# A change to a kernel

A Trainium2 kernel in raw Bass. Each change is traced through the code before it is run; then its result is given, and at the end why.

## The inputs

The reference program's inputs, by name, type and shape:

~~~text
x: float32 [3125, 128]
src: int32 [53125]
dst: int32 [53125]
edge_attr_32: float32 [53125, 32]
L0_gnn_W: float32 [128, 128]
L0_gnn_att: float32 [256]
L0_gnn_bias: float32 [128]
L1_gnn_Wq: float32 [128, 128]
L1_gnn_bq: float32 [128]
L1_gnn_Wk: float32 [128, 128]
L1_gnn_bk: float32 [128]
L1_gnn_Wv: float32 [128, 128]
L1_gnn_bv: float32 [128]
L1_gnn_We: float32 [32, 8]
L1_gnn_be: float32 [8]
L1_gnn_Wo: float32 [128, 128]
L1_gnn_bo: float32 [128]
L1_gnn_gamma: float32 [128]
L1_gnn_beta: float32 [128]
~~~

## The kernel

This version passes the check below. Parts that the changes do not touch are left out, as marked.

~~~python
from contextlib import ExitStack
import concourse.bass as bass
from concourse import mybir
F32 = mybir.dt.float32
BF16 = mybir.dt.bfloat16
I32 = mybir.dt.int32
ALU = mybir.AluOpType
ACT = mybir.ActivationFunctionType
AX = mybir.AxisListType
NODES, EDGES, F, ED, H = 3125, 53125, 128, 32, 8
DH = F // H
P = 128
BN = 125
BLOCKS = NODES // BN
TILES = -(-EDGES // P)
FULL = EDGES // P
REST = EDGES - FULL * P
GV = P // H
GROUPS = -(-(TILES + BLOCKS - 1) // GV)
VISITS = GROUPS * GV
UNROLL = 3
QV = 4
VP = 112
VK = VISITS // VP
GK = VP // GV
SLOT = DH + 2
W0 = F + H
W1 = 2 * F
ROW = 2 * P + 2
ATTR_C = 16
PAD_DST = 4000
BIG = float(2 ** 100)
# ... lines 33 to 39 stand in the diff
def gnn_kernel(nc, x, src, dst, edge_attr, w0, att, bias0, wq, bq, wk, bk, wv, bv, we, be, wo, bo, gamma,
               beta, out):
    ctx = ExitStack()
    def sb(name, shape, dt=F32):
        return ctx.enter_context(nc.sbuf_tensor(name, shape, dt))
    def sem(name):
        return ctx.enter_context(nc.semaphore(name))
    def wait(eng, s, value):
        if not isinstance(value, int) or value > 0:
            if isinstance(s, Signal):
                eng.wait_ge(s.s, s.base + value)
            else:
                eng.wait_ge(s, value)
    with ctx:
        edge_rows = nc.dram_tensor("edge_rows", (TILES + 1, ROW), I32, kind="Internal").ap()
        bias_rows = nc.dram_tensor("bias_rows", (TILES + 1, P * H), F32, kind="Internal").ap()
        attr_tail = nc.dram_tensor("attr_tail", (GROUPS * ATTR_C, ED), F32, kind="Internal").ap()
        table0 = nc.dram_tensor("table0", (NODES, W0), F32, kind="Internal").ap()
        table1 = nc.dram_tensor("table1", (NODES, W1), F32, kind="Internal").ap()
        xs = sb("xs", [BN, BLOCKS, F])
        hn = sb("hn", [BN, BLOCKS, F])
        h0b = sb("h0b", [P, VISITS * H])
        h0 = h0b[0:BN, 0:BLOCKS * W0].rearrange("p (b f) -> p b f", f=W0)
        ebias = h0b[:, 0:VISITS * H].rearrange("p (v h) -> p v h", h=H)
        nd = sb("nd", [BN, BLOCKS, 2 * H])
# ... lines 65 to 67 left out
        eb_nat = qe[:, 0:VISITS * H]
        q_sb = qe[0:BN, 0:BLOCKS * F].rearrange("p (b f) -> p b f", f=F)
        G = sb("G", [P, UNROLL, GV, W1])
        kv = G[0:BN, :, :, :].rearrange("p u v f -> p (u v f)")[:, 0:BLOCKS * W1].rearrange(
            "p (b f) -> p b f", f=W1)
        work = G[0:BN, :, :, :].rearrange("p u v f -> p (u v f)")[:, 0:BLOCKS * F].rearrange(
            "p (b f) -> p b f", f=F)
        work2 = G[0:BN, :, :, :].rearrange("p u v f -> p (u v f)")[:, BLOCKS * F:2 * BLOCKS * F].rearrange(
# ... lines 76 to 80 left out
        S = sb("S", [P, UNROLL, GV, BN])
        ST_ = sb("ST", [P, GV, P])
        ST = ST_[0:BN, :, :]
# ... lines 84 to 87 left out
        rows = sb("rows", [P, 2, VISITS])
        chain_pen = rows[0:H, :, :]
        offs = [rows[32 * k + 32:32 * k + 33, 0, :].bitcast(I32) for k in range(3)]
        def views(tensor, start, shapes):
            made, at = [], start
            for parts, shape, dt in shapes:
# ... lines 94 to 99 left out
                names = "abc"[:len(shape)]
                made.append(v.rearrange(f"p ({' '.join(names)}) -> p {' '.join(names)}", **dict(zip(names, shape)))
                            if len(shape) > 1 else v)
# ... lines 103 to 108 stand in the diff
        HT, Rep = views(ST_[:, :, :].rearrange("p v e -> p (v e)"), 0, (
            (P, (2, 3 * BN), F32), (VP, (GK, GV * H), F32)))
        nst_, rows_f = views(PV[:, :, :, :].rearrange("p v h k -> p (v h k)"), 0, (
            (BN, (6, BLOCKS * H), F32), (VP, (VK, ROW), F32)))
        nst = nst_.rearrange("p k (b h) -> p k b h", h=H)
        pen = sb("pen", [P, GROUPS, P + 1], BF16)
        pcur = sb("pcur", [P, UNROLL, P + 1], BF16)
        idx_all = sb("idx_all", [P, VISITS + UNROLL * GV], I32)
        idx_stage = sb("idx_stage", [P, UNROLL, GV], I32)
        lid = sb("lid", [P, VISITS])
        first_lid = sb("first_lid", [H, GROUPS])
# ... lines 120 to 126 left out
        D = sb("D", [H, UNROLL, 2, GV + 1])
# ... lines 128 to 161 left out
        Wqkv = sb("Wqkv", [P, 3 * F])
        Wo = sb("Wo", [P, F])
        WeBD = sb("WeBD", [P, QV, H])
        rowv = sb("rowv", [BN, 7, F])
        be_r = sb("be_r", [P, H])
        st = sb("st", [BN, 6, BLOCKS])
        bank = [ctx.enter_context(nc.psum_tensor(f"bank{i}", [P, 512], F32)) for i in range(8)]
        tp = bank[0:2]
        ex = bank[2:4]
        ms = bank[4:6]
        sT = bank[6]
        sm = bank[7]
        s_dst, s_x, s_w, s_pad, s_er, s_bz = (sem(n) for n in (
# ... lines 175 to 186 left out
        s_idx0 = sem("first_indices")
        s_watt, s_wps, s_wc = sem("att_blocks"), sem("weights_products"), sem("weights_ready")
        s_tab = [sem("table0_out"), sem("table1_out")]
# ... lines 190 to 197 stand in the diff
                         ps_ready=1, pT=1, pcols=1, pv_ready=4, mm_done=GV, acc_added=GV, df=2, r8_ready=1,
                         ohf_ready=1, al_mm=1, al_ready=1, rescaled=1, idx_staged=1, pcur_ready=1)
        loop_sem = {k: sem(k) for k in LOOP_SEMS}
        class Layer:
            def __init__(self, n):
                self.sem = {k: sem(f"{k}_{n}") for k in NODE_SEMS} | loop_sem
                self.base = {k: (n == 1) * GROUPS * v for k, v in LOOP_SEMS.items()}
            def __getitem__(self, k):
                return Signal(self.sem[k], self.base.get(k, 0))
        L = [Layer(0), Layer(1)]
        s_gath = [[sem(f"gathered_{u}_{j}") for j in range(GV // QV)] for u in range(UNROLL)]
        a_T, a_Te, a_mm, a_out = sem("attrT_ps"), sem("attrT"), sem("bias_mm"), sem("bias_sb")
        s_fin_on, s_fT, s_fTe, s_fo, s_fh = (sem(n) for n in ("mean_msgs", "msgsT_ps", "msgsT", "projected", "projected_used"))
        X1 = sem("x1_ready")
        NODE_SEMS = NODE_SEMS[:5]
        F_ = Layer("f")
        NPOOL = 16
# ... lines 215 to 220 stand in the diff
            with eng.Fori(1, (GROUPS - 1) // UNROLL) as i:
                for k in range(UNROLL):
                    step(UNROLL * i + (1 + k), (1 + k) % UNROLL, i + (1 + k) // UNROLL, True, True, True)
            for g in range(GROUPS, GROUPS + behind):
                step(g, g % UNROLL, g // UNROLL, False, g == GROUPS, True)
        @block.sync
        def _(sp):
# ... lines 228 to 245 left out
            sp.dma_start(xs[:, :, :], x.rearrange("(b p) f -> p b f", p=BN)).then_inc(s_x, 16)
            m = EDGES - 127 * TILES
            sp.dma_start(attr_tail[0:m, :], edge_attr[127 * TILES:EDGES, :]).then_inc(s_tail, 16)
# ... lines 249 to 252 left out
            sp.dma_start(bias_rows[TILES:TILES + 1, :], acc[0:1, :, :].rearrange("p b f -> p (b f)")[:, 0:P * H]).then_inc(s_bz, 16)
            table0_v = table0.rearrange("(b p) f -> p b f", p=BN)
            for n, (b0, nb) in enumerate(CHUNKS):
                wait(sp, L[0]["feat_out"], n + 1)
                sp.dma_start(table0_v[:, b0:b0 + nb, :], h0[:, b0:b0 + nb, :]).then_inc(s_tab[0], 16)
            sp.wait_ge(s_tail, 48)
            sp.wait_ge(s_penfree, -(-GROUPS // 3))
            def step(g, u, i, new, mid, old):
                wait(sp, a_T, g - UNROLL + 1)
                to = attr_in[:, u, :]
                for lo, hi in ((0, 112), (112, 127)):
                    sp.dma_start(to[lo:hi, :],
                                 bass.AP(tensor=edge_attr.tensor, offset=lo * TILES * ED + g * (ATTR_C * ED),
                                         ap=[[TILES * ED, hi - lo], [1, ATTR_C * ED]])).then_inc(s_attr[u], 16)
# ... lines 267 to 283 stand in the diff
            sp.wait_ge(s_er, 160)
            sp.wait_ge(s_bz, 16)
        @block.gpsimd
        def _(pool):
            n = [0]
            Rep4 = Rep.rearrange("p r (v h) -> p r v h", h=H)
            def then(ins):
                n[0] += 1
                ins.then_inc(s_pool, 1)
                pool.wait_ge(s_pool, n[0])
# ... lines 294 to 330 left out
            def gathers(n, table, w):
                s = L[n]
# ... lines 333 to 340 left out
                                bass.IndirectOffsetOnAxis(ap=idx_stage[:, u, v:v + 1], axis=0)
                            ).then_inc(s_gath[u][j], 16)
                run_groups(pool, step, behind=0)
# ... lines 344 to 359 stand in the diff
            for k in range(2):
                act.dma_start(attc[:, k:k + 1], att.rearrange("(t p a) -> t p a", p=P, a=1)[k]).then_inc(s_w, 16)
            for k, w in enumerate((wq, wk, wv)):
                act.dma_start(Wqkv[:, F * k:F * k + F], w).then_inc(s_w, 16)
            act.dma_start(Wo[:, :], wo).then_inc(s_w, 16)
            act.wait_ge(s_v, 5)
            for c in range(QV):
                act.dma_start(WeBD[ED * c:ED * c + ED, c, :], we).then_inc(s_w, 16)
            for k, b in enumerate((bias0, bq, bk, bv, bo, gamma, beta)):
                act.dma_start(rowv[:, k, :], b.rearrange("(a f) -> a f", a=1).to_broadcast([BN, F])).then_inc(s_w, 16)
            act.dma_start(be_r[:, :], be.rearrange("(a f) -> a f", a=1).to_broadcast([P, H])).then_inc(s_w, 16)
            act.wait_ge(s_vt, 2)
            act.activation(idx_all[:, 0:VISITS], tp[0][:, 0:VISITS], ACT.Copy).then_inc(s_vte, 1)
            act.activation(lid[:, :], tp[1][:, 0:VISITS], ACT.Copy).then_inc(s_vte, 1)
            act.wait_ge(s_vte, 2)
            act.activation(idx_stage[:, :, :].rearrange("p u v -> p (u v)"), idx_all[:, 0:UNROLL * GV], ACT.Copy).then_inc(s_idx0, 1)
            act.wait_ge(s_vt, 3)
            for k, w in enumerate((H * SLOT, F, 3 * 2 * H)):
                act.activation(offs[k], ex[0][0:1, 0:VISITS], ACT.Copy, scale=float(w)).then_inc(s_vte, 1)
            act.wait_ge(s_vt, 4)
            for k in range(2):
                to = chain_pen[:, k, :].rearrange("p (g v) -> p g v", v=GV)
                act.activation(to[:, :, ::-1] if k else to, bank[4 + k][0:H, 0:VISITS].rearrange("p (g v) -> p g v", v=GV),
# ... lines 383 to 412 stand in the diff
                wait(act, s_penfree, c - 1)
                act.activation(prod[:, c % 2, 0:ng * (P + 2)], ms[c % 2][:, 0:ng * (P + 2)], ACT.Copy,
                               scale=BIG).then_inc(s_pene, 1)
            def layer(n):
                s = L[n]
                pen_f = pen[:, :, :].rearrange("p g e -> p (g e)")
                def evac(g, j):
                    wait(act, s["t_done"], 4 * g + j + 1)
                    wait(act, s["expanded"], 4 * (g - 1) + j + 1)
                    act.activation((ST if n else ST_b)[:, QV * j:QV * j + QV, :],
                                   tp[j % 2][0:BN, :].rearrange("p (v e) -> p v e", v=QV), ACT.Copy).then_inc(s.sem["st_ready"], 1)
                def step(g, u, i, new, mid, old):
                    q = g - 1
                    k = 2 - n
                    if mid and n == 0:
                        wait(act, s["scoreT"], q + 1)
                        wait(act, s["dd_ready"], 2 * q)
                        act.activation(esT[:, :], sT[:, P:2 * P], ACT.Copy).then_inc(s.sem["esT_ready"], 1)
# ... lines 431 to 437 left out
                    if new:
                        if n == 0:
# ... lines 440 to 445 left out
                            act.activation(attrT[:, :], ex[1][:, :], ACT.Copy).then_inc(a_Te, 1)
# ... lines 447 to 450 left out
                    if new:
# ... lines 452 to 454 left out
                        act.activation(pcur[:, u, :], pen_f[:, bass.ds(g * (P + 1), P + 1)], ACT.Copy).then_inc(s.sem["pcur_ready"], 1)
                        for j in range(GV // QV):
                            act.wait_ge(s_gath[u][j], gathered(n, u, i))
                        act.activation(idx_stage[:, u, :], idx_all[:, bass.ds((g + UNROLL) * GV, GV)], ACT.Copy).then_inc(s.sem["idx_staged"], 1)
                    if mid:
                        wait(act, s["pT"], q + 1)
                        wait(act, s["mm_done"], GV * q)
                        act.activation(PV[:, :, :, DH:DH + k].rearrange("p v h k -> p (v h) k"),
                                       sT[:, 2 * P:(2 + k) * P].rearrange("p (k c) -> p c k", k=k), ACT.Copy).then_inc(s.sem["pcols"], 1)
                    if new and n == 0:
                        wait(act, a_mm, g + 1)
                        act.activation(eb_nat[:, bass.ds(g * (ATTR_C * H), ATTR_C * H)], sm[:, 256:256 + ATTR_C * H],
                                       ACT.Copy).then_inc(a_out, 1)
                run_groups(act, step)
            act.wait_ge(s_penfree, -(-GROUPS // 3))
# ... lines 470 to 487 stand in the diff
            t4 = TILES // QV
            pe.wait_ge(s_const, 2)
            pe.wait_ge(s_fl, 1)
            for w in range(2):
                for k in range(QV):
                    last = pe.matmul(bank[w][0:BLOCKS - 1, k:TILES:QV], FLB_[:, w * QV + k, :], ident[0:t4, 0:t4], start=True, stop=True)
            last.then_inc(s_flT, 1)
            pe.wait_ge(s_ge, 1)
            pe.matmul(bank[2][0:VP, 0:TILES], ones[0:BLOCKS - 1, 0:VP], ge[:, 1, :], start=True, stop=True).then_inc(s_diff, 1)
# ... lines 497 to 501 left out
            for k in range(VK):
                last = pe.transpose(tp[0][:, VP * k:VP * k + VP], rows_f[:, k, 0:P], iv)
            last.then_inc(s_vt, 1)
            pe.wait_ge(s_vlid, 1)
            for k in range(VK):
                last = pe.transpose(tp[1][:, VP * k:VP * k + VP], lid_v[:, k, :], iv)
            last.then_inc(s_vt, 1)
            for k in range(VK):
                last = pe.matmul(ex[0][0:1, VP * k:VP * k + VP], vstat[:, 5, k:k + 1], iv, start=True, stop=True)
            last.then_inc(s_vt, 1)
            for m in range(2):
                for k in range(VK):
                    last = pe.matmul(bank[4 + m][0:H, VP * k:VP * k + VP],
                                     chain_b[:, m, k, :], iv, start=True, stop=True)
            last.then_inc(s_vt, 1)
# ... lines 517 to 528 stand in the diff
                wait(pe, L[0]["feat_out"], n - 1)
                wait(pe, L[0]["feat_done"], n - 1)
                for k in range(nb):
                    last = pe.matmul(ex[n % 2][0:BN, k * (F + 2 * H):(k + 1) * (F + 2 * H)], HT[:, n % 2, k * BN:k * BN + BN],
                                     WA[:, :], start=True, stop=True)
                last.then_inc(L[0].sem["feat"], 1)
            pe.wait_ge(s_const, 3)
            pe.wait_ge(s_vte, 7)
            for c in range(-(-GROUPS // 3)):
                wait(pe, s_pene, c - 1)
                for g in range(3 * c, min(3 * c + 3, GROUPS)):
                    last = pe.matmul(ms[c % 2][:, (g % 3) * (P + 2):(g % 3 + 1) * (P + 2)],
                                     Rep[:, g % GK, :], rows_f[:, g // GK, P:ROW],
                                     start=True, stop=True)
                last.then_inc(s_pent, 1)
            def layer(n):
# ... lines 545 to 547 left out
                def one_hot_T(g, u, j):
                    wait(pe, s["S_ready"], 4 * g + j + 1)
                    wait(pe, s["st_ready"], 4 * g + j - 1)
                    for k in range(QV):
                        last = pe.transpose(tp[j % 2][0:BN, k * P:k * P + P], S[:, u, QV * j + k, :], ident[:, :])
                    last.then_inc(s.sem["t_done"], 1)
                def expand(g, j):
# ... lines 555 to 559 left out
                    for k in range(QV):
                        v = QV * j + k
                        off = pe.snap(regs[v], min_val=0, max_val=(BLOCKS - 1) * width)
                        if n:
                            last = pe.matmul(ex[j % 2][:, k * F:k * F + F], ST[:, v, :], nodes[:, bass.ds(off, F)], start=True, stop=True)
                            continue
                        for part in range(3):
                            last = pe.matmul(ex[0][:, v * 2 * H:(v + 1) * 2 * H], ST_b[:, v, :],
# ... lines 568 to 580 left out
                def step(g, u, i, new, mid, old):
# ... lines 582 to 609 left out
                    if mid:
# ... lines 611 to 615 left out
                        for k in range(2):
                            last = pe.matmul(sm[:, 64 + GV * k:64 + GV * k + GV], HselT[:, :, :].rearrange("p v h -> p (v h)"),
# ... lines 618 to 639 left out
                    if new and n == 0:
                        pe.wait_ge(s_attr[u], 48 * (i + 1))
                        wait(pe, a_Te, g)
                        for k in range(QV):
                            last = pe.transpose(ex[1][:, k * P:k * P + P], attr_in[:, u, k * P:k * P + P], ident[:, :])
                        last.then_inc(a_T, 1)
# ... lines 646 to 656 left out
                    if new and n == 0:
                        wait(pe, a_Te, g + 1)
                        wait(pe, a_out, g)
                        wait(pe, s["al_ready"], g)
                        for k in range(QV):
                            last = pe.matmul(sm[:, 256 + 32 * k:256 + 32 * k + 32], attrT[:, k * P:k * P + P],
                                             WeBD[:, :, :].rearrange("p c h -> p (c h)"), start=True, stop=True)
                        last.then_inc(a_mm, 1)
                run_groups(pe, step)
            pe.wait_ge(s_w, 19 * 16)
            wait(pe, L[0]["feat_done"], len(CHUNKS) + 1)
            layer(0)
            m = 0
            for n, (b0, nb) in enumerate(CHUNKS):
# ... lines 671 to 689 stand in the diff
                last.then_inc(s_fT, 1)
                pe.wait_ge(s_fTe, n + 1)
                wait(pe, s_fh, n - 1)
                for k in range(nb):
                    last = pe.matmul(ex[n % 2][0:BN, k * F:k * F + F], HT[:, n % 2, k * BN:k * BN + BN], Wo[:, :],
                                     start=True, stop=True)
                last.then_inc(s_fo, 1)
        @block.vector
        def _(ve):
            n_v = [0]
            def then(ins):
                n_v[0] += 1
                ins.then_inc(s_v, 1)
                ve.wait_ge(s_v, n_v[0])
            regs = [ve.alloc_register(f"ve_off{k}") for k in range(GV)]
            then(ve.memset(WeBD[:, :, :], 0.0))
            ve.memset(idx_all[:, VISITS:], 0).then_inc(s_v, 1)
            ve.memset(D[:, :, :, :], LOW).then_inc(s_v, 1)
# ... lines 708 to 724 left out
            ve.scalar_tensor_tensor(ge[:, 1, :], bank[0][0:BLOCKS - 1, 0:TILES], thr_col[0:BLOCKS - 1, :], ge[:, 0, :],
                                    op0=ALU.is_lt, op1=ALU.mult).then_inc(s_ge, 1)
# ... lines 727 to 730 left out
            then(ve.tensor_tensor_scan(vend[:, :], vtmp[:, 0, :], bank[2][0:VP, 0:TILES], 0.0, ALU.add, ALU.add))
            for k in range(VK):
                then(ve.scalar_tensor_tensor(vtmp[:, 1, :], vend[:, :], vcol[:, k:k + 1], vend[:, :], op0=ALU.is_le, op1=ALU.mult))
                ve.tensor_reduce(vstat[:, 1, k:k + 1], vtmp[:, 1, :], AX.X, ALU.max).then_inc(s_v, 1)
                n_v[0] += 1
                then(ve.tensor_scalar(vtmp[:, 0, :], vend[:, :], vcol[:, k:k + 1], None, op0=ALU.is_le))
                then(ve.tensor_reduce(vstat[:, 0, k:k + 1], vtmp[:, 0, :], AX.X, ALU.add))
            ve.tensor_copy(tidx[:, :], vstat[:, 0, :]).then_inc(s_tidx, 1)
            ve.wait_ge(s_w, 19 * 16)
            ve.wait_ge(s_const, 3)
            for k in range(2):
                ve.tensor_scalar(attblk[:, k * H:k * H + H], headmask[:, :], attc[:, k:k + 1], None, op0=ALU.mult).then_inc(s_v, 1)
            n_v[0] += 2
            ve.wait_ge(s_v, n_v[0])
            ve.sem_inc(s_watt, 1)
# ... lines 746 to 773 stand in the diff
            then(ve.tensor_tensor(cmpb[:, :, :], rows_f[:, :, P + 1:P + 2].to_broadcast([VP, VK, BLOCKS - 1]),
                                  thr_row[0:VP, :].unsqueeze(1).to_broadcast([VP, VK, BLOCKS - 1]), ALU.is_ge))
            then(ve.tensor_reduce(vstat[:, 2, :], cmpb[:, :, :], AX.X, ALU.add))
            then(ve.tensor_tensor(vstat[:, 3, :], vcol[:, :], vstat[:, 1, :], ALU.subtract))
            then(ve.tensor_tensor(vstat[:, 4, :], vstat[:, 3, :], vstat[:, 2, :], ALU.add))
            then(ve.tensor_scalar(vstat[:, 5, :], vstat[:, 4, :], float(BLOCKS - 1), None, op0=ALU.min))
            then(ve.tensor_scalar(vstat[:, 6, :], vstat[:, 5, :], float(BN), None, op0=ALU.mult))
            then(ve.tensor_tensor(vstat[:, 7, :], rows_f[:, :, P], rows_f[:, :, 2 * P], ALU.subtract))
            then(ve.tensor_tensor(vstat[:, 8, :], rows_f[:, :, P + 1], rows_f[:, :, 2 * P + 1], ALU.subtract))
            ve.tensor_copy(chain_b[:, :, :, :].rearrange("p m k h -> p (m k) h"),
                           vstat[:, 7:9, :].rearrange("p m k -> p (m k)").unsqueeze(2).to_broadcast([VP, 2 * VK, H])
                           ).then_inc(s_v, 1)
            n_v[0] += 1
            then(ve.tensor_tensor(lid_v[:, :, :], rows_f[:, :, P + 1:2 * P + 1],
# ... lines 788 to 794 stand in the diff
            ve.scalar_tensor_tensor(nd[:, :, H:2 * H], nst[:, 0, :, :], SLOPE, nst[:, 0, :, :], op0=ALU.mult,
                                    op1=ALU.max).then_inc(s_v, 1)
            n_v[0] += 1
            ve.wait_ge(s_v, n_v[0])
            then(ve.tensor_copy(nd3[:, :, 0, :], nd[:, :, :]))
            then(ve.tensor_tensor(nd[:, :, :], nd[:, :, :], nd3[:, :, 0, :], ALU.subtract))
            then(ve.tensor_copy(nd3[:, :, 1, :], nd[:, :, :]))
            then(ve.tensor_tensor(nd[:, :, :], nd[:, :, :], nd3[:, :, 1, :], ALU.subtract))
            ve.tensor_copy(nd3[:, :, 2, :], nd[:, :, :]).then_inc(L[0].sem["feat_done"], 1)
            for c in range(-(-GROUPS // 3)):
                ng = min(3, GROUPS - 3 * c)
                ve.wait_ge(s_pene, c + 1)
                d = prod[:, c % 2, 0:ng * (P + 2)].rearrange("p (g e) -> p g e", g=ng)
                ve.tensor_tensor(pen[:, 3 * c:3 * c + ng, :], d[:, :, 0:P + 1], d[:, :, 1:P + 2], ALU.subtract).then_inc(s_penfree, 1)
            ve.wait_ge(s_penfree, -(-GROUPS // 3))
            ve.wait_ge(s_vte, 8)
            ve.wait_ge(s_bz, 16)
            def layer(n):
# ... lines 813 to 1044 left out
                    qk_sum(3)
                    add(15)
                    scores()
# ... lines 1048 to 1097 stand in the diff
_OUTS = [((3125, 128), 'float32')]
def kernel(**inputs):
    import numpy as _np
# ... lines 1101 to 1109 left out
    for i, (shape, dtype) in enumerate(_OUTS):
# ... lines 1111 to 1114 left out
    got = tuple(r.results[0][f"out_{i}_dram"] for i in range(len(_OUTS)))
    return got[0]
~~~

## The check

Each version is built for the chip and then run in the instruction-level simulator with its race detector on. The run must end, and the outputs must be finite and agree with the reference within bounds. A version can fail by a data race, a semaphore race, a deadlock, NaN or inf, wrong values, a read of memory that it has not written, or a refusal by the build. The simulator fills memory that was never written with NaN and refuses most reads of bytes that still belong to an earlier tile.

## Change 1, to the kernel above

~~~diff
--- before.py
+++ after.py
@@ -33,7 +33,7 @@
 LOW = -BIG
 SLOPE = 0.2
 CHUNKS = [(s, min(3, BLOCKS - s)) for s in range(0, BLOCKS, 3)]
-LN_CHUNK = 5
+FEAT_BANKS = 4
 class Signal:
     def __init__(self, s, base):
         self.s, self.base = s, base
@@ -103,6 +103,7 @@
                 at += size
             return made
         S_flat = S[:, :, :, :].rearrange("p k v n -> p (k v n)")
+        work3 = S_flat[0:BN, 0:BLOCKS * F].rearrange("p (b f) -> p b f", f=F)
         dst_nat, ge, vend, vtmp, lid_v, FLB_, cmpb, iota_i = views(S_flat, 0, (
             (TILES // QV, (QV * P,), I32), (BLOCKS - 1, (2, TILES), F32), (VP, (TILES,), F32), (VP, (2, TILES), F32),
             (VP, (VK, P), F32), (TILES // QV, (2 * QV, BLOCKS - 1), F32), (VP, (VK, BLOCKS - 1), F32), (P, (P,), I32)))
@@ -190,8 +191,11 @@
         s_ebout, s_ebin, s_ebt, s_ebe = sem("bias_rows_out"), sem("bias_rows_in"), sem("bias_transposed"), sem("bias_copied")
         s_ebfin = sem("bias_complete")
         s_out = sem("out_written")
+        s_xb, s_self, s_hp, s_kvb, s_hrelu, s_xbeta, s_hbo, s_norm, s_res = (sem(n) for n in (
+            "x_plus_bias0", "loop_sums", "loop_messages", "keys_values_complete", "h_rectified", "x_plus_beta", "h_plus_bo",
+            "normalised", "result"))
         s_go = sem("quarters_gathered")
-        NODE_SEMS = ("xc", "sq", "var", "std", "hn", "hT_ps", "hT", "feat", "feat_out", "feat_done")
+        NODE_SEMS = ("xc", "sq", "var", "std", "hn", "hT_ps", "hT", "feat", "feat_out", "feat_done", "kv_copied")
         LOOP_SEMS = dict(S_ready=4, t_done=4, st_ready=4, expanded=4, qk_done=0, score_parts=1, scores_ready=1,
                          es_ready=1, scoreT=1, esT_ready=1, smax_ready=1, edge_scans=2, rh_ready=1, hop1=1, x_done=1,
                          carry=1, u_done=1, hop2=1, cc_mul=1, cc_done=1, f_done=1, m_done=1, dd_ready=2, p_ready=1,
@@ -215,6 +219,8 @@
         block = ctx.enter_context(nc.Block())
         def gathered(n, u, i):
             return 16 * QV * (i + 1 + n * len(range(u, GROUPS, UNROLL)))
+        def feat_bank(b):
+            return (ex + ms)[b % FEAT_BANKS]
         def run_groups(eng, step, behind=2):
             for g in range(UNROLL + 1):
                 step(g, g % UNROLL, g // UNROLL, True, g > 0, g > 1)
@@ -267,17 +273,18 @@
                 sp.dma_start(to[127:128, :], bass.AP(tensor=attr_tail.tensor, offset=g * (ATTR_C * ED),
                                                      ap=[[ATTR_C * ED, 1], [1, ATTR_C * ED]])).then_inc(s_attr[u], 16)
             run_groups(sp, step, behind=0)
-            sp.wait_ge(s_ebfin, 1)
+            sp.wait_ge(a_out, GROUPS)
             sp.dma_start(bias_rows.rearrange("t c -> (t c)")[0:P * TILES * H].rearrange("(p c) -> p c", p=P),
                          eb_nat[:, 0:TILES * H]).then_inc(s_ebout, 16)
             table1_v = table1.rearrange("(b p) f -> p b f", p=BN)
             for n, (b0, nb) in enumerate(CHUNKS):
-                wait(sp, L[1]["feat_out"], b0 + nb)
+                wait(sp, s_kvb, n + 1)
                 sp.dma_start(table1_v[:, b0:b0 + nb, :], kv[:, b0:b0 + nb, :]).then_inc(s_tab[1], 16)
-            sp.wait_ge(s_out, 1)
             out_v = out.rearrange("(b p) f -> p b f", p=BN)
-            sp.dma_start(out_v, work[:, :, :]).then_inc(s_out, 16)
-            sp.wait_ge(s_out, 17)
+            for n, (b0, nb) in enumerate(CHUNKS):
+                sp.wait_ge(s_res, n + 1)
+                sp.dma_start(out_v[:, b0:b0 + nb, :], work[:, b0:b0 + nb, :]).then_inc(s_out, 16)
+            sp.wait_ge(s_out, 16 * len(CHUNKS))
             sp.wait_ge(s_tab[0], 16 * len(CHUNKS))
             sp.wait_ge(s_tab[1], 16 * len(CHUNKS))
             sp.wait_ge(s_ebout, 16)
@@ -344,16 +351,37 @@
             pool.wait_ge(s_idx0, 1)
             pool.wait_ge(s_tab[0], 16 * len(CHUNKS))
             gathers(0, table0, W0)
+            pool.wait_ge(s_w, 19 * 16)
+            pool.tensor_tensor(xs[:, :, :], xs[:, :, :], rowv[:, 0, :].unsqueeze(1).to_broadcast([BN, BLOCKS, F]), ALU.add).then_inc(s_xb, 1)
             pool.wait_ge(s_ebout, 16)
             pool.wait_ge(s_bz, 16)
             wait(pool, L[0]["pv_ready"], 4 * GROUPS)
             for k in range(VK):
                 pool.indirect_dma_start(bias_v[:, k, :, :].rearrange("p e h -> p (e h)"), None, bias_rows,
                                         bass.IndirectOffsetOnAxis(ap=tidx[:, k:k + 1], axis=0)).then_inc(s_ebin, 16)
+            pool.wait_ge(s_self, 1)
+            for b0, nb in CHUNKS:
+                b = slice(b0, b0 + nb)
+                pool.tensor_tensor(hn[:, b, :].rearrange("p b (h d) -> p b h d", d=DH),
+                                   h0[:, b, 0:F].rearrange("p b (h d) -> p b h d", d=DH),
+                                   nst[:, 2, b, :].unsqueeze(3).to_broadcast([BN, nb, H, DH]), ALU.mult).then_inc(s_hp, 1)
+            for b0, nb in CHUNKS:
+                wait(pool, L[1]["kv_copied"], b0 + nb)
+                pool.tensor_tensor(kv[:, b0:b0 + nb, :], kv[:, b0:b0 + nb, :],
+                                   rowv[:, 2:4, :].rearrange("p k f -> p (k f)").unsqueeze(1).to_broadcast([BN, nb, 2 * F]),
+                                   ALU.add).then_inc(s_kvb, 1)
             pool.wait_ge(s_tab[1], 16 * len(CHUNKS))
             pool.wait_ge(s_ebt, VK * H)
             pool.wait_ge(s_idx0, 2)
             gathers(1, table1, W1)
+            pool.wait_ge(s_hrelu, 1)
+            pool.tensor_tensor(hn[:, :, :], hn[:, :, :], rowv[:, 4, :].unsqueeze(1).to_broadcast([BN, BLOCKS, F]), ALU.add).then_inc(s_hbo, 1)
+            pool.tensor_tensor(xs[:, :, :], xs[:, :, :], rowv[:, 6, :].unsqueeze(1).to_broadcast([BN, BLOCKS, F]), ALU.add).then_inc(s_xbeta, 1)
+            pool.wait_ge(s_xbeta, 1)
+            for n, (b0, nb) in enumerate(CHUNKS):
+                b = slice(b0, b0 + nb)
+                pool.wait_ge(s_norm, n + 1)
+                pool.tensor_tensor(work[:, b, :], work[:, b, :], xs[:, b, :], ALU.add).then_inc(s_res, 1)
         @block.scalar
         def _(act):
             act.dma_start(w0n[:, :], w0).then_inc(s_w, 16)
@@ -383,30 +411,42 @@
                                ACT.Copy, scale=BIG).then_inc(s_vte, 1)
             act.wait_ge(s_vt, 5)
             act.activation(first_lid[:, :], sm[0:H, 256:256 + GROUPS], ACT.Copy).then_inc(s_vte, 1)
-            def square(s, source):
-                for c in range(BLOCKS // LN_CHUNK):
-                    b = slice(LN_CHUNK * c, LN_CHUNK * c + LN_CHUNK)
-                    wait(act, s["xc"], c + 1)
-                    act.activation(work2[:, b, :], source[:, b, :], ACT.Square).then_inc(s.sem["sq"], 1)
-                wait(act, s["var"], 1)
-                act.activation(st[:, 3, :], st[:, 2, :], ACT.Sqrt).then_inc(s.sem["std"], 1)
-            square(L[0], hn)
+            def deviations(s, c, source, scrap):
+                wait(act, s["xc"], c + 1)
+                b0, nb = CHUNKS[c]
+                for b in range(b0, b0 + nb):
+                    last = act.activation(scrap[:, b, :], source[:, b, :], ACT.Square, bias=st[:, 1, b:b + 1],
+                                          accum_out=st[:, 2, b:b + 1])
+                last.then_inc(s.sem["sq"], 1)
+            def root(s, c):
+                wait(act, s["var"], c + 1)
+                b0, nb = CHUNKS[c]
+                act.activation(st[:, 4, b0:b0 + nb], st[:, 3, b0:b0 + nb], ACT.Sqrt).then_inc(s.sem["std"], 1)
+            def transposed(s, n, used, count, rectify=True):
+                wait(act, s["hT_ps"], n + 1)
+                wait(act, used, count)
+                nb = CHUNKS[n][1]
+                act.activation(HT[:, n % 2, 0:nb * BN], tp[n % 2][:, 0:nb * BN], ACT.Relu if rectify else ACT.Copy).then_inc(s.sem["hT"], 1)
+            def features0(n):
+                b0, nb = CHUNKS[n]
+                if n == 0:
+                    wait(act, s_wc, 2)
+                wait(act, L[0]["feat"], n + 1)
+                got = ex[n % 2][0:BN, 0:nb * (F + 2 * H)].rearrange("p (b f) -> p b f", b=nb)
+                act.activation(h0[:, b0:b0 + nb, :], got[:, :, 0:W0], ACT.Copy).then_inc(L[0].sem["feat_out"], 1)
+                act.activation(nd[:, b0:b0 + nb, 0:H], got[:, :, W0:W0 + H], ACT.Copy).then_inc(L[0].sem["feat_done"], 1)
             act.wait_ge(s_wps, 2)
             act.activation(WA[:, 0:F], sm[:, 0:F], ACT.Copy).then_inc(s_wc, 1)
             act.activation(WA[:, F:F + 2 * H], sm[:, F:F + 2 * H], ACT.Copy).then_inc(s_wc, 1)
-            def transposed(s, n, nb, used, count):
-                wait(act, s["hT_ps"], n + 1)
-                wait(act, used, count)
-                act.activation(HT[:, n % 2, 0:nb * BN], tp[n % 2][:, 0:nb * BN], ACT.Copy).then_inc(s.sem["hT"], 1)
-            for n, (b0, nb) in enumerate(CHUNKS):
-                transposed(L[0], n, nb, L[0]["feat"], n - 1)
-                wait(act, L[0]["feat"], n + 1)
-                act.activation(h0[:, b0:b0 + nb, :],
-                               ex[n % 2][0:BN, 0:nb * (F + 2 * H)].rearrange("p (b f) -> p b f", b=nb)[:, :, 0:W0],
-                               ACT.Copy).then_inc(L[0].sem["feat_out"], 1)
-                act.activation(nd[:, b0:b0 + nb, 0:H],
-                               ex[n % 2][0:BN, 0:nb * (F + 2 * H)].rearrange("p (b f) -> p b f", b=nb)[:, :, W0:W0 + H],
-                               ACT.Copy).then_inc(L[0].sem["feat_done"], 1)
+            for k in range(len(CHUNKS) + 3):
+                if k < len(CHUNKS):
+                    deviations(L[0], k, xs, work2)
+                if 0 <= k - 1 < len(CHUNKS):
+                    root(L[0], k - 1)
+                if 0 <= k - 2 < len(CHUNKS):
+                    transposed(L[0], k - 2, L[0]["feat"], k - 3)
+                if 0 <= k - 3:
+                    features0(k - 3)
             for c in range(-(-GROUPS // 3)):
                 ng = min(3, GROUPS - 3 * c)
                 act.wait_ge(s_pent, c + 1)
@@ -470,18 +510,37 @@
             layer(0)
             wait(act, L[0]["idx_staged"], GROUPS)
             act.activation(idx_stage[:, :, :].rearrange("p u v -> p (u v)"), idx_all[:, 0:UNROLL * GV], ACT.Copy).then_inc(s_idx0, 1)
-            square(L[1], hn)
-            for n, (b0, nb) in enumerate(CHUNKS):
-                transposed(L[1], n, nb, L[1]["feat_done"], CHUNKS[n - 1][0] if n else 0)
+            for k in range(len(CHUNKS) + 3):
+                if k < len(CHUNKS):
+                    deviations(L[1], k, xs, work3)
+                if 0 <= k - 1 < len(CHUNKS):
+                    root(L[1], k - 1)
+                if 0 <= k - 2 < len(CHUNKS):
+                    transposed(L[1], k - 2, L[1]["feat_done"], CHUNKS[k - 3][0] if k > 2 else 0)
+                if 0 <= k - 3:
+                    b0, nb = CHUNKS[k - 3]
+                    for b in range(b0, b0 + nb):
+                        wait(act, L[1]["feat_done"], b + 1)
+                        act.activation(kv[:, b, :], feat_bank(b)[0:BN, F:3 * F], ACT.Copy).then_inc(L[1].sem["kv_copied"], 1)
+            act.activation(hn[:, :, :], hn[:, :, :], ACT.Relu).then_inc(s_hrelu, 1)
             for h in range(H):
                 act.wait_ge(s_ebt, VK * (h + 1))
-                act.activation(ebias[:, :, h], ms[h % 2][:, 0:VISITS], ACT.Copy).then_inc(s_ebe, 1)
+                act.activation(ebias[:, :, h], ms[h % 2][:, 0:VISITS], ACT.Identity, bias=be_r[:, h:h + 1]).then_inc(s_ebe, 1)
             layer(1)
-            for n, (b0, nb) in enumerate(CHUNKS):
+            def msgs_transposed(n):
                 act.wait_ge(s_fT, n + 1)
                 wait(act, s_fo, n - 1)
+                nb = CHUNKS[n][1]
                 act.activation(HT[:, n % 2, 0:nb * BN], tp[n % 2][:, 0:nb * BN], ACT.Copy).then_inc(s_fTe, 1)
-            square(F_, work)
+            msgs_transposed(0)
+            msgs_transposed(1)
+            for k in range(len(CHUNKS) + 1):
+                if k + 2 < len(CHUNKS):
+                    msgs_transposed(k + 2)
+                if k < len(CHUNKS):
+                    deviations(F_, k, hn, work3)
+                if k:
+                    root(F_, k - 1)
         @block.tensor
         def _(pe):
             regs = [pe.alloc_register(f"pe_off{k}") for k in range(GV)]
@@ -517,12 +576,13 @@
             pe.wait_ge(s_vte, 2)
             pe.matmul(sm[0:H, 256:256 + GROUPS], E0[:, :], lid[:, 0:VISITS:GV], start=True, stop=True).then_inc(s_vt, 1)
             def transposes(s, n, b0, nb):
-                wait(pe, s["hn"], (b0 + nb - 1) // LN_CHUNK + 1)
+                wait(pe, s["hn"], n + 1)
                 wait(pe, s["hT"], n - 1)
                 for k in range(nb):
                     last = pe.transpose(tp[n % 2][:, k * BN:k * BN + BN], hn[:, b0 + k, :], ident[0:BN, 0:BN])
                 last.then_inc(s.sem["hT_ps"], 1)
             pe.wait_ge(s_vte, 5)
+            wait(pe, s_wc, 2)
             for n, (b0, nb) in enumerate(CHUNKS):
                 transposes(L[0], n, b0, nb)
                 wait(pe, L[0]["hT"], n + 1)
@@ -671,19 +731,19 @@
                 transposes(L[1], n, b0, nb)
                 wait(pe, L[1]["hT"], n + 1)
                 for k in range(nb):
-                    wait(pe, L[1]["feat_out"], m - 1)
-                    pe.matmul(ex[m % 2][0:BN, 0:3 * F], HT[:, n % 2, k * BN:k * BN + BN], Wqkv[:, :],
+                    wait(pe, L[1]["feat_out"], m - FEAT_BANKS + 1)
+                    pe.matmul(feat_bank(m)[0:BN, 0:3 * F], HT[:, n % 2, k * BN:k * BN + BN], Wqkv[:, :],
                               start=True, stop=True).then_inc(L[1].sem["feat_done"], 1)
                     m += 1
+            wait(pe, L[1]["feat_out"], BLOCKS)
             pe.wait_ge(s_ebin, 16 * VK)
             for h in range(H):
                 wait(pe, s_ebe, h - 1)
                 for k in range(VK):
                     pe.transpose(ms[h % 2][:, VP * k:VP * k + VP], bias_v[:, k, :, h], ident[0:VP, 0:VP]).then_inc(s_ebt, 1)
-            wait(pe, L[1]["feat_out"], BLOCKS)
             layer(1)
             for n, (b0, nb) in enumerate(CHUNKS):
-                pe.wait_ge(s_fin_on, 1)
+                pe.wait_ge(s_fin_on, n + 1)
                 wait(pe, s_fTe, n - 1)
                 for k in range(nb):
                     last = pe.transpose(tp[n % 2][:, k * BN:k * BN + BN], work2[:, b0 + k, :], ident[0:BN, 0:BN])
@@ -746,28 +806,22 @@
             then(ve.tensor_reduce(Hsel[:, :], ident[:, :].rearrange("p (v h) -> p h v", h=H), AX.X, ALU.add))
             then(ve.tensor_scalar(Wqkv[:, 0:F], Wqkv[:, 0:F], DH ** -0.5, None, op0=ALU.mult))
             then(ve.tensor_scalar(rowv[:, 1, :], rowv[:, 1, :], DH ** -0.5, None, op0=ALU.mult))
-            def layernorm(s, source, to, relu):
-                for c in range(BLOCKS // LN_CHUNK):
-                    b = slice(LN_CHUNK * c, LN_CHUNK * c + LN_CHUNK)
-                    then(ve.tensor_reduce(st[:, 0, b], source[:, b, :], AX.X, ALU.add))
-                    then(ve.tensor_scalar(st[:, 1, b], st[:, 0, b], 1.0 / F, None, op0=ALU.mult))
-                    ve.tensor_tensor(to[:, b, :], source[:, b, :], st[:, 1, b].unsqueeze(2).to_broadcast([BN, LN_CHUNK, F]),
-                                     ALU.subtract).then_inc(s.sem["xc"], 1)
-                for c in range(BLOCKS // LN_CHUNK):
-                    b = slice(LN_CHUNK * c, LN_CHUNK * c + LN_CHUNK)
-                    wait(ve, s["sq"], c + 1)
-                    then(ve.tensor_reduce(st[:, 0, b], work2[:, b, :], AX.X, ALU.add))
-                ve.tensor_scalar(st[:, 2, :], st[:, 0, :], 1.0 / F, 1e-5, op0=ALU.mult, op1=ALU.add).then_inc(s.sem["var"], 1)
-                wait(ve, s["std"], 1)
-                then(ve.reciprocal(st[:, 4, :], st[:, 3, :]))
-                for c in range(BLOCKS // LN_CHUNK):
-                    b = slice(LN_CHUNK * c, LN_CHUNK * c + LN_CHUNK)
-                    r = st[:, 4, b].unsqueeze(2).to_broadcast([BN, LN_CHUNK, F])
-                    if relu:
-                        ve.scalar_tensor_tensor(to[:, b, :], to[:, b, :], 0.0, r, op0=ALU.max, op1=ALU.mult).then_inc(s.sem["hn"], 1)
-                    else:
-                        ve.tensor_tensor(to[:, b, :], to[:, b, :], r, ALU.mult).then_inc(s.sem["hn"], 1)
-                wait(ve, s["hn"], BLOCKS // LN_CHUNK)
+            def sums_of(s, c, source):
+                b = slice(CHUNKS[c][0], sum(CHUNKS[c]))
+                then(ve.tensor_reduce(st[:, 0, b], source[:, b, :], AX.X, ALU.add))
+                ve.tensor_scalar(st[:, 1, b], st[:, 0, b], -1.0 / F, None, op0=ALU.mult).then_inc(s.sem["xc"], 1)
+            def variance(s, c):
+                b = slice(CHUNKS[c][0], sum(CHUNKS[c]))
+                wait(ve, s["sq"], c + 1)
+                ve.tensor_scalar(st[:, 3, b], st[:, 2, b], 1.0 / F, 1e-5, op0=ALU.mult, op1=ALU.add).then_inc(s.sem["var"], 1)
+            def normalise(s, c, source, to):
+                b0, nb = CHUNKS[c]
+                wait(ve, s["std"], c + 1)
+                then(ve.reciprocal(st[:, 5, b0:b0 + nb], st[:, 4, b0:b0 + nb]))
+                for b in range(b0, b0 + nb):
+                    last = ve.tensor_scalar(to[:, b, :], source[:, b, :], st[:, 1, b:b + 1], st[:, 5, b:b + 1],
+                                            op0=ALU.add, op1=ALU.mult)
+                last.then_inc(s.sem["hn"], 1)
             ve.wait_ge(s_rows, 16 * VK)
             ve.tensor_copy(rows_f[:, :, :], rows_i[:, :, :]).then_inc(s_rowsf, 1)
             ve.wait_ge(s_rowsf, 1)
@@ -788,7 +842,13 @@
                                   vstat[:, 6, :].unsqueeze(2).to_broadcast([VP, VK, P]), ALU.subtract))
             ve.sem_inc(s_vlid, 1)
             ve.wait_ge(s_x, 16)
-            layernorm(L[0], xs, hn, True)
+            for k in range(len(CHUNKS) + 2):
+                if k < len(CHUNKS):
+                    sums_of(L[0], k, xs)
+                if 0 <= k - 1 < len(CHUNKS):
+                    variance(L[0], k - 1)
+                if 0 <= k - 2:
+                    normalise(L[0], k - 2, xs, hn)
             wait(ve, L[0]["feat_out"], len(CHUNKS))
             wait(ve, L[0]["feat_done"], len(CHUNKS))
             then(ve.tensor_tensor(nst[:, 0, :, :], h0[:, :, F:W0], nd[:, :, 0:H], ALU.add))
@@ -1048,50 +1108,65 @@
                 run_groups(ve, step)
                 wait(ve, s["acc_added"], GV * GROUPS)
             layer(0)
-            ve.wait_ge(a_out, GROUPS)
-            v3 = eb_nat[:, 0:TILES * H].rearrange("p (c h) -> p c h", h=H)
-            ve.tensor_tensor(v3, v3, be_r[:, :].unsqueeze(1).to_broadcast([P, TILES, H]), ALU.add).then_inc(s_ebfin, 1)
             accs = acc[:, :, :].rearrange("p b (h k) -> p b h k", h=H)
             lsum, pself = accs[:, :, :, DH], accs[:, :, :, DH + 1]
-            def bh(t):
-                return t.unsqueeze(3).to_broadcast([BN, BLOCKS, H, DH])
             def flat(t):
                 return t.rearrange("p b (h d) -> p b h d", d=DH)
             accm = accs[:, :, :, 0:DH]
             then(ve.tensor_tensor(nst[:, 0, :, :], lsum, pself, ALU.add))
             then(ve.tensor_scalar(nst[:, 1, :, :], nst[:, 0, :, :], 0.0, None, op0=ALU.is_equal))
-            then(ve.tensor_tensor(nst[:, 2, :, :], nst[:, 1, :, :], pself, ALU.add))
+            ve.tensor_tensor(nst[:, 2, :, :], nst[:, 1, :, :], pself, ALU.add).then_inc(s_self, 1)
             then(ve.tensor_tensor(nst[:, 3, :, :], nst[:, 1, :, :], nst[:, 0, :, :], ALU.add))
             then(ve.reciprocal(nst[:, 4, :, :], nst[:, 3, :, :]))
-            then(ve.tensor_tensor(flat(work), flat(h0[:, :, 0:F]), bh(nst[:, 2, :, :]), ALU.mult))
-            then(ve.tensor_tensor(flat(work), flat(work), accm, ALU.add))
-            then(ve.tensor_tensor(flat(work), flat(work), bh(nst[:, 4, :, :]), ALU.mult))
-            then(ve.tensor_tensor(work, work, xs[:, :, :], ALU.add))
-            then(ve.tensor_tensor(xs[:, :, :], work, rowv[:, 0, :].unsqueeze(1).to_broadcast([BN, BLOCKS, F]), ALU.add))
+            ve.wait_ge(s_xb, 1)
+            ve.wait_ge(s_ebout, 16)
+            for k in range(len(CHUNKS) + 4):
+                if k < len(CHUNKS):
+                    b0, nb = CHUNKS[k]
+                    b = slice(b0, b0 + nb)
+                    ve.wait_ge(s_hp, k + 1)
+                    then(ve.tensor_tensor(flat(hn[:, b, :]), flat(hn[:, b, :]), accm[:, b, :, :], ALU.add))
+                    then(ve.tensor_tensor(flat(hn[:, b, :]), flat(hn[:, b, :]), nst[:, 4, b, :].unsqueeze(3).to_broadcast([BN, nb, H, DH]), ALU.mult))
+                    then(ve.tensor_tensor(xs[:, b, :], hn[:, b, :], xs[:, b, :], ALU.add))
+                    sums_of(L[1], k, xs)
+                if 0 <= k - 1 < len(CHUNKS):
+                    variance(L[1], k - 1)
+                if 0 <= k - 2 < len(CHUNKS):
+                    normalise(L[1], k - 2, xs, hn)
+                if 0 <= k - 4:
+                    b0, nb = CHUNKS[k - 4]
+                    for b in range(b0, b0 + nb):
+                        wait(ve, L[1]["kv_copied"], b + 1)
+                        ve.tensor_tensor(q_sb[:, b, :], feat_bank(b)[0:BN, 0:F], rowv[:, 1, :], ALU.add).then_inc(L[1].sem["feat_out"], 1)
+            then(ve.memset(D[:, :, :, :], LOW))
             then(ve.memset(acc[:, :, :], 0.0))
-            then(ve.memset(D[:, :, :, :], LOW))
-            layernorm(L[1], xs, hn, True)
-            ve.wait_ge(s_ebout, 16)
-            for b in range(BLOCKS):
-                wait(ve, L[1]["feat_done"], b + 1)
-                then(ve.tensor_tensor(q_sb[:, b, :], ex[b % 2][0:BN, 0:F], rowv[:, 1, :], ALU.add))
-                ve.tensor_tensor(kv[:, b, :], ex[b % 2][0:BN, F:3 * F], rowv[:, 2:4, :].rearrange("p k f -> p (k f)"),
-                                 ALU.add).then_inc(L[1].sem["feat_out"], 1)
             ve.wait_ge(s_ebe, H)
             layer(1)
             then(ve.tensor_scalar(nst[:, 0, :, :], lsum, 1e-8, None, op0=ALU.add))
             then(ve.reciprocal(nst[:, 1, :, :], nst[:, 0, :, :]))
-            ve.tensor_tensor(flat(work2), accm, bh(nst[:, 1, :, :]), ALU.mult).then_inc(s_fin_on, 1)
-            then(ve.tensor_tensor(hn[:, :, :], hn[:, :, :], rowv[:, 4, :].unsqueeze(1).to_broadcast([BN, BLOCKS, F]), ALU.add))
-            for n, (b0, nb) in enumerate(CHUNKS):
-                ve.wait_ge(s_fo, n + 1)
-                ve.tensor_tensor(hn[:, b0:b0 + nb, :], ex[n % 2][0:BN, 0:nb * F].rearrange("p (b f) -> p b f", b=nb),
-                                 hn[:, b0:b0 + nb, :], ALU.add).then_inc(s_fh, 1)
-            ve.wait_ge(s_fh, len(CHUNKS))
-            layernorm(F_, hn, work, False)
-            then(ve.tensor_tensor(work, work, rowv[:, 5, :].unsqueeze(1).to_broadcast([BN, BLOCKS, F]), ALU.mult))
-            then(ve.tensor_tensor(work, work, rowv[:, 6, :].unsqueeze(1).to_broadcast([BN, BLOCKS, F]), ALU.add))
-            ve.tensor_tensor(work, work, xs[:, :, :], ALU.add).then_inc(s_out, 1)
+            for b0, nb in CHUNKS:
+                b = slice(b0, b0 + nb)
+                ve.tensor_tensor(flat(work2[:, b, :]), accm[:, b, :, :], nst[:, 1, b, :].unsqueeze(3).to_broadcast([BN, nb, H, DH]),
+                                 ALU.mult).then_inc(s_fin_on, 1)
+            ve.wait_ge(s_hbo, 1)
+            for k in range(len(CHUNKS) + 2):
+                if k < len(CHUNKS):
+                    b0, nb = CHUNKS[k]
+                    b = slice(b0, b0 + nb)
+                    ve.wait_ge(s_fo, k + 1)
+                    ve.tensor_tensor(hn[:, b, :], ex[k % 2][0:BN, 0:nb * F].rearrange("p (b f) -> p b f", b=nb),
+                                     hn[:, b, :], ALU.add).then_inc(s_fh, 1)
+                    ve.wait_ge(s_fh, k + 1)
+                    sums_of(F_, k, hn)
+                if 0 <= k - 1 < len(CHUNKS):
+                    variance(F_, k - 1)
+                if 0 <= k - 2:
+                    b0, nb = CHUNKS[k - 2]
+                    b = slice(b0, b0 + nb)
+                    normalise(F_, k - 2, hn, work)
+                    wait(ve, F_["hn"], k - 1)
+                    ve.tensor_tensor(work[:, b, :], work[:, b, :], rowv[:, 5, :].unsqueeze(1).to_broadcast([BN, nb, F]),
+                                     ALU.mult).then_inc(s_norm, 1)
 _INS = ['x', 'src', 'dst', 'edge_attr_32', 'L0_gnn_W', 'L0_gnn_att', 'L0_gnn_bias', 'L1_gnn_Wq', 'L1_gnn_bq',
         'L1_gnn_Wk', 'L1_gnn_bk', 'L1_gnn_Wv', 'L1_gnn_bv', 'L1_gnn_We', 'L1_gnn_be', 'L1_gnn_Wo', 'L1_gnn_bo',
         'L1_gnn_gamma', 'L1_gnn_beta']
~~~

### Trace

1. The hunks, in order.
- Constants: `LN_CHUNK` goes, `FEAT_BANKS = 4` comes. `work3` is a view of S, 25·128 = 3200 of its 6000 floats.
- Nine new semaphores and `kv_copied`; `feat_bank` rotates over ex[0], ex[1], ms[0], ms[1].
- SP: bias rows wait on `a_out`, table1 on `s_kvb`, and the output leaves in nine DMAs on `s_res`.
- Pool: adds for xs, hn, kv and work.
- ACT: variance through `accum_out`, Relu at the transpose, kv evacuation, `be_r` as the bias of ebias.
- PE: waits on `hn`, `s_wc`, `feat_out` and `s_fin_on`; the `feat_out` BLOCKS wait moves ahead of the bias transposes.
- DVE: layernorm split in three and run as a pipeline over CHUNKS.

2. Constants. TILES = 416, GROUPS = 28, VISITS = 448, VK = 4. CHUNKS has eight chunks of 3 blocks and one of 1, (24, 1). `st` has six rows: 0 sum, 1 minus mean, 2 squares, 3 variance, 4 root, 5 reciprocal. All exist.

3. Does layer 0's pipeline hang? DVE k does sums(k), variance(k-1), normalise(k-2); ACT k does deviations(k), root(k-1), transposed(k-2), features0(k-3). At ACT k=2, transposed(0) needs hT_ps 1, hence hn 1 from DVE k=2, which needs std 1 from ACT k=1. At ACT k=3, transposed(1) needs PE to pass chunk 0's matmuls, which need only hT 1 and `s_wc` 2; both WA copies precede the loop. For chunk n, PE asks feat_out n-1, given by features0(n-2), earlier on ACT than transposed(n). The last trip, k=11, runs features0(8). No cycle.

4. Are st rows ordered? `xc` is on the write of row 1, and `sq` is on the last activation of the chunk. The Trainium skill's ScalarE queue is strict FIFO (PSUM page), so the earlier activations of that queue come first. `var`, then `std`, return to DVE, and the reciprocal sits inside `then(`, which closes the VectorE read-after-write hazard. Row 1 is read by `normalise` after `std`, which descends from `xc`. Square with bias −mean and a sum gives Σ(x−mean)², scaled by 1/F plus 1e-5: the old value.

5. Does dropping max from `normalise` alter h? Layer 0 uses hn only through `transposed`, which applies Relu. In layer 1 the transposed copy is rectified and `act.activation(hn..., ACT.Relu)` rectifies the residual. That write follows all transposes by ACT's wait on hT_ps 9. Pool's bo add waits `s_hrelu`. The scale is positive, so Relu commutes with it.

6. Who touches xs? Pool's bias0 add follows gathers(0) and so table0, every feature and every normalise of layer 0. DVE waits `s_xb` before adding to xs. Beta is added after `s_hrelu`; normalise(L1) reads lead through hn, hT_ps and ACT to that. Pool waits `s_xbeta` before the final add. Ordered.

7. Could pool's read of h0 collide with ebias, which shares h0b? DVE waits `s_hp` for each chunk before its later `feat_out` increments. PE waits feat_out 25 before the bias transposes, and ACT writes ebias only after `s_ebt`. The moved PE wait closes this. The same wait clears the ms banks, newly used for features, before the bias transposes overwrite them. nst row 2, in PV, is read by pool before s_hp, so layer 1's PV writes come after.

8. Layer 1 pipeline. PE m waits feat_out m-3. Chunk 0 (m=0..2) is free; m=4 needs 1, m=5 needs 2. feat_out 1..3 come at DVE k=4, which needs kv_copied 1..3 from ACT k=3, and std 3 from root(2) in ACT k=3. ACT k=3 first needs transposed(1), i.e. hT_ps 2, whose PE transposes come before m=3. ACT k=4 needs hT_ps 3, after m=5, met by DVE k=4, which needs nothing later than ACT k=3. Middle: ACT k=9 needs transposes(7) after m=20, which needs feat_out 17, DVE k=9's chunk 5, copied at ACT k=8. Last: m=24 needs 21, given at DVE k=10; DVE ends at k=12, ACT at k=11. No cycle.

9. PSUM: do ACT and DVE meet in one bank? DVE reads `[0:BN, 0:F]` after `kv_copied` b+1, and PE rewrites the bank only after feat_out, which follows DVE. 384 fp32 columns fit one bank. HT reuse: transposed(2) waits feat_done ≥ 3, the three matmuls of chunk 0. ms and ex are free of layer 0, as DVE waited `acc_added` 16·28 before any L1 hn.

10. SBUF aliases. work3 lies in S, so kv in G no longer collides with the squares. Layer 0's reads of S precede `mm_done` and `acc_added`; layer 1's S writes by DVE follow its waits on `sq`. The layout of bias_v is left out. Its gather waits pv_ready, the read of G, while PE may still use S then, so a place in S would be unordered.

11. kv bytes: ACT writes, pool adds after `kv_copied` b0+nb, SP sends after `s_kvb` n+1, and gathers(1) waits all of `s_tab[1]` and `s_ebt` 32. Pool operands are all SBUF, with three free dimensions at most.

12. Bias: be is now added at ebias for every visit, where the zero row formerly gave 0 for padding. Could that reach the output? The penalty carries BIG = 2^100, beside which be vanishes, at the step from the last real dst to PAD_DST, though the score code that applies it is left out; and the lid of padding, PAD_DST less at most 24·125, is at least 1000, past the 125 nodes of a block. All real edges get the same sum.

13. Tail. ACT k does msgs(k+2), deviations(k), root(k-1). At k=1, msgs(3) needs PE past chunk 2's matmul, which needs s_fh 1 from DVE k=0; that needs only s_fo 1. DVE k=2's normalise(0) needs root(0), ACT k=1. At the end root(8) is at ACT k=9, fed by variance(8) at DVE k=9. F_ keeps xc, sq, var, std, hn, exactly those used. Gamma waits `F_["hn"]` k-1, then pool adds xs, then nine DMAs bring s_out to 144, the awaited value.

14. The forecast is a pass. The riskiest new access is pool's late read of h0 beside ebias, closed by `wait(pe, L[1]["feat_out"], BLOCKS)` ahead of the bias transposes. What remains is the unseen views and the padding visits.

Verdict before the run: it passes the check (chance of passing: 82 in 100).

### Result

The version passed the check.

## Why change 1 passed

A near version failed with a data race:

~~~text
PsumBankConflict: PSUM bank conflict (core 0): PE WRITE(bank4) and the earlier Activation READ(bank4) both use PSUM bank 4, partitions 0-31, and nothing orders them: the earlier instruction is Activation instruction #532 and engine PE is only synchronized with Activation instructions through #530.
Prior Instruction I-1900 : ACT Activation wait:S[feat_done_1]>=23 out=[dt.float32@G_set+5632:[[12288, 125], [1, 256]]] in=[dt.float32@bank4_set+128:[[512, 125], [1, 256]], 0, 1, 0] func=ActivationFunctionType.Copy  update:S[kv_copied_1]++1
[cut]
~~~

From that version to this one:

~~~diff
--- before.py
+++ after.py
@@ -736,4 +736,5 @@
                               start=True, stop=True).then_inc(L[1].sem["feat_done"], 1)
                     m += 1
+            wait(pe, L[1]["feat_out"], BLOCKS)
             pe.wait_ge(s_ebin, 16 * VK)
             for h in range(H):
@@ -741,5 +742,4 @@
                 for k in range(VK):
                     pe.transpose(ms[h % 2][:, VP * k:VP * k + VP], bias_v[:, k, :, h], ident[0:VP, 0:VP]).then_inc(s_ebt, 1)
-            wait(pe, L[1]["feat_out"], BLOCKS)
             layer(1)
             for n, (b0, nb) in enumerate(CHUNKS):
~~~

The weak place is the two `ms` banks. `feat_bank` puts blocks 2 and 3 of every four there, so block 22 is in bank 4 and block 23 in bank 5. Right after the feature matmuls, PE writes the bias transposes to `ms[h % 2]`, starting with bank 4. Its last feature wait, `wait(pe, L[1]["feat_out"], m - FEAT_BANKS + 1)` at m = 24, asks for 21, which covers blocks 0 to 20 only. `s_ebin` follows the bias-row gather, which does not depend on the copies to `kv`. The line that holds is `wait(pe, L[1]["feat_out"], BLOCKS)` before the loop over heads. DVE raises `feat_out` after `kv_copied` and its own bank read, so 25 covers both readers.

The near version has that wait after the transposes. Its prior instruction waits `feat_done_1` >= 23 and writes offset 5632 = 22·256: block 22's copy from bank 4. PE was synchronized through #530. Two activations before block 22's copy, ACT's order has chunk 8's copy to `HT`, which PE awaits with `hT` 9; `feat_out` 21 implies only the copies up to block 20, which come before that. The message as shown does not name the PE write, but after m = 22 PE's next writes to bank 4 are the h = 0 transposes, and those of h = 2 wait `s_ebe` 1, which ACT gives after all its copies to `kv`. In the earlier kernel the features used only `ex`, so the late wait was harmless there.

The rule is in the message, and the Trainium skill's PSUM page agrees: two engines on one bank and quadrant must be ordered.

The trace in hindsight. The forecast was right. Step 7 decided it: the moved wait "clears the ms banks, newly used for features, before the bias transposes overwrite them". Step 14 weighs the danger elsewhere, on pool's read of `h0`; there the m = 24 wait for 21 already suffices, since DVE waits `s_hp` 9 at k = 8 and gives `feat_out` 21 at k = 10. Only the bank readers of blocks 22 and 23 need more than 21 before the transposes: they need 24, which the wait for 25 includes. Steps 10 and 12 rested on left-out lines, the place of `bias_v` and the use of the padding penalty; the pass settles both for this simulator and check. No chip run is shown.

To carry over. When a rotation of PSUM banks grows into banks that a later phase writes, check that the later phase's first write waits for the last readers of the rotation, since the rotation's own wait leaves its final trips uncovered.
